# A change to a kernel

A Trainium2 kernel in raw Bass. Each change is traced through the code before it is run; then its result is given, and at the end why.

## The inputs

From the reference program:

~~~python
kernel_name = 'mk_xattn_seq_d2_seqx_r8_bd6df9'
~~~

The reference program's inputs, by name, type and shape:

~~~text
x: float32 [4, 256, 256]
ctx_2048: float32 [4, 512, 256]
L0_xattn_w_q: float32 [256, 256]
L0_xattn_w_k: float32 [256, 256]
L0_xattn_w_v: float32 [256, 256]
L0_xattn_w_o: float32 [256, 256]
L0_xattn_alpha: float32 []
L1_xattn_ln1_scale: float32 [256]
L1_xattn_ln1_offset: float32 [256]
L1_xattn_wq1: float32 [256, 2048]
L1_xattn_bq1: float32 [2048]
L1_xattn_wk1: float32 [256, 2048]
L1_xattn_bk1: float32 [2048]
L1_xattn_wv1: float32 [256, 2048]
L1_xattn_bv1: float32 [2048]
L1_xattn_wo1: float32 [2048, 256]
L1_xattn_bo1: float32 [256]
L1_xattn_bias_k1: float32 [1, 1, 16, 128]
L1_xattn_bias_v1: float32 [1, 1, 16, 128]
L1_xattn_ln2_scale: float32 [256]
L1_xattn_ln2_offset: float32 [256]
L1_xattn_wq2: float32 [256, 2048]
L1_xattn_bq2: float32 [2048]
L1_xattn_wk2: float32 [256, 2048]
L1_xattn_bk2: float32 [2048]
L1_xattn_wv2: float32 [256, 2048]
L1_xattn_bv2: float32 [2048]
L1_xattn_wo2: float32 [2048, 256]
L1_xattn_bo2: float32 [256]
L1_xattn_bias_k2: float32 [1, 1, 16, 128]
L1_xattn_bias_v2: float32 [1, 1, 16, 128]
L1_xattn_ln_mlp_scale: float32 [256]
L1_xattn_ln_mlp_offset: float32 [256]
L1_xattn_w_fc1: float32 [256, 1024]
L1_xattn_b_fc1: float32 [1024]
L1_xattn_w_fc2: float32 [1024, 256]
L1_xattn_b_fc2: float32 [256]
~~~

## The kernel

This version passes the check below. Parts that the changes do not touch are left out, as marked.

~~~python
from contextlib import ExitStack
import concourse.bass as bass
from concourse import mybir
F32 = mybir.dt.float32
F32R = mybir.dt.float32r
ALU = mybir.AluOpType
ACT = mybir.ActivationFunctionType
AX_X = mybir.AxisListType.X
P = 128
B, LQ, D = 4, 256, 256
T = 512
HEADS, DH = 16, 128
F = 1024
QT = LQ // P
DC = D // P
# ... lines 16 to 19 left out
UNITS = 2 * B
EPS = 1e-5
# ... lines 22 to 24 left out
HI, LO = 0, 1
PASSES = ((HI, LO), (LO, HI), (HI, HI))
# ... lines 27 to 31 left out
    second = ["xT1", "cT10", "cT11", "G1"]
    slots = []
    for b in range(B):
        ahead = [f"xT{b+2}", f"cT{b+2}0", f"cT{b+2}1", f"G{b+2}"] if b < B - 2 else []
        slots.append((["vec", "WoT", "N"] if b == 0 else []) + ahead + [[], ["K0", "K1"], ["Va", "Vb", "RA0"], ["RA1", "RA2"]][b])
    tail = ["Q", "RA3", "RB0"]
    return first, second, slots, tail, first + second + sum(slots, []) + tail
def xattn_kernel(nc, A):
    first_fills, second_fills, slot_fills, tail_fills, fill_order = startup_fills()
    FILL = {name: n for n, name in enumerate(fill_order)}
    NF0 = len(fill_order)
    MLP_FILL = NF0 + 2 * 5 * B * PAIRS - 5
    def unit(l, r, k):
        return r * UNITS + (B + UNITS * PAIRS * l + k)
# ... lines 46 to 53 stand in the diff
    LAST_AT = [LOOP_AT[l] + PER_PAIR[l] * (PAIRS - 1) for l in range(2)]
    def use0(what):
        return USES0.index(what)
    def use_last(l, what):
        return LAST_AT[l] + LAST[l].index(what)
    def use_out(l, r, b):
        if isinstance(r, int) and r == PAIRS - 1:
            return use_last(l, f"out{b}")
        return r * PER_PAIR[l] + (LOOP_AT[l] + (b + 1 if l == 0 and b else b))
    def use_ra(r):
        return use_last(0, "ra") if isinstance(r, int) else r * PER_PAIR[0] + (LOOP_AT[0] + 1)
    USES = LAST_AT[1] + len(LAST[1])
    with ExitStack() as ctx:
        def sb(name, shape, dt=F32):
            return ctx.enter_context(nc.sbuf_tensor(name, shape, dt))
        def ps(name, shape):
            return ctx.enter_context(nc.psum_tensor(name, shape, F32))
        def sem(name):
            return ctx.enter_context(nc.semaphore(name))
        scores = ps("scores", [P, QT, T])
        probsT_ps = ps("probsT_ps", [P, TC, LQ])
        proj = [ps(f"proj{i}", [P, 512]) for i in range(2)]
        mix_ps = ps("mix_ps", [P, 512])
        out_ps = ps("out_ps", [P, 512])
        cT = sb("cT", [P, 2, DC, B * T], F32R)
        hT = sb("hT", [P, 2, DC, B * LQ], F32R)
        wS = sb("wS", [P, 2, 4, DC, PW], F32R)
        kT = sb("kT", [P, 2, 2, T], F32R)
        qT = sb("qT", [P, 2, 2, LQ], F32R)
        vS = sb("vS", [P, 2, 2, TC, PW], F32R)
        probsT = sb("probsT", [P, 2, TC, LQ], F32R)
        mixT = sb("mixT", [P, 2, 2, LQ], F32R)
# ... lines 86 to 92 left out
        gS = sb("gS", [P, 2, DC, LQ], F32R)
        rS = sb("rS", [P, 2, 2, D], F32R)
        wbS = sb("wbS", [P, 2, 2, DC, HEADS], F32R)
        pbT = sb("pbT", [P, 2, LQ], F32R)
# ... lines 97 to 107 left out
        h_full = sb("h_full", [P, DC, LQ])
# ... lines 109 to 118 left out
        wb_full = sb("wb_full", [P, 2, DC, HEADS])
        rt_raw = sb("rt_raw", [P, 2, 2, DC, HEADS])
        rt = sb("rt", [P, DC, P])
        r_full = sb("r_full", [P, D])
        wb_two = sb("wb_two", [P, DC, 2])
        p_pair = sb("p_pair", [P, B * QT, 2])
        act_bias = sb("act_bias", [P, 2, 2])
        nsb = sb("nsb", [P, B * QT, HEADS])
        mx = sb("mx", [P, QT])
        shift = sb("shift", [P, QT])
        z = sb("z", [P, QT])
        eb = sb("eb", [P, QT])
        zsum = sb("zsum", [P, QT])
        rz = sb("rz", [P, QT])
# ... lines 133 to 139 stand in the diff
        d_x = sem("d_x")
        d_vec = sem("d_vec")
        d_small = sem("d_small")
        d_wq, d_wo, d_bk = sem("d_ck_wq"), sem("d_ck_wo"), sem("d_ck_bk")
        d_w = [sem(f"d_w_{n}") for n in "kqvo"]
        d_out = sem("d_out")
        fill_done, fill_hi, fill_lo = sem("fill_done"), sem("fill_hi"), sem("fill_lo")
        scores_done, max_ready, shift_ready, exp_done = sem("scores_done"), sem("max_ready"), sem("shift_ready"), sem("exp_done")
        act_bias_ready, eb_ready, zsum_ready, rz_ready, norm_done = sem("act_bias_ready"), sem("eb_ready"), sem("zsum_ready"), sem("rz_ready"), sem("norm_done")
        pt_done, pt_hi, pt_lo = sem("pt_done"), sem("pt_hi"), sem("pt_lo")
        mix_done, mix_hi, mix_lo = sem("mix_done"), sem("mix_hi"), sem("mix_lo")
        out_done, out_free = sem("out_done"), sem("out_free")
        w_ready = [sem(f"w_ready_{n}") for n in "kqvo"]
        split_hi = [sem(f"split_hi_{n}") for n in "kqvo"]
        w0_hi, w0_ready = sem("w0_hi"), sem("w0_ready")
# ... lines 155 to 161 stand in the diff
        mlp_hi, mlp_ready = sem("mlp_hi"), sem("mlp_ready")
        down_done, result_ready = sem("down_done"), sem("result_ready")
        w0_dram = [A["L0_xattn_w_k"], A["L0_xattn_w_q"], A["L0_xattn_w_v"], A["L0_xattn_w_o"]]
        def stage_dram(l, name):
            return A[f"L1_xattn_{name}{l + 1}"]
        def pair_dram(l, w, r):
            if w == WO:
                v = stage_dram(l, "wo").rearrange("(h d) n -> d h n", d=DH)
                return v[:, bass.ds(r * 2, 2), :]
            v = stage_dram(l, {WK: "wk", WQ: "wq", WV: "wv"}[w]).rearrange("(c p) n -> p c n", p=P)
            return v[:, :, bass.ds(r * PW, PW)]
        block = ctx.enter_context(nc.Block())
        @block.sync
        def _(sp):
# ... lines 176 to 255 left out
            sp.dma_start(w2_raw, A["L1_xattn_w_fc2"].rearrange("(c p) n -> p c n", p=P)).then_inc(d_w0[1], 16)
            out_dram = A["out"].rearrange("b (t p) d -> b p t d", p=P)
            for b in range(B):
                sp.wait_ge(result_ready, b + 1)
                sp.dma_start(out_dram[b], x[:, QT * b:QT * (b + 1), :]).then_inc(d_out, 16)
            sp.wait_ge(d_out, 16 * B)
        @block.gpsimd
        def _(pool):
            links = [0]
            def link(ins):
                links[0] += 1
                ins.then_inc(pool_chain, 1)
                pool.wait_ge(pool_chain, links[0])
            nc.gpsimd.memset(vec_raw[:], 0.0).then_inc(consts_ready, 1)
# ... lines 270 to 275 stand in the diff
            nc.gpsimd.memset(p_bias[:, :, 0:1], 1.0).then_inc(consts_ready, 1)
            def split(hi, lo, raw, hi_sem, hi_count, done_sem):
                one = ones[:, 0:1].rearrange("p (a b) -> p a b", a=1).broadcast_to(raw.shape)
                nc.gpsimd.tensor_tensor(hi, raw, one, ALU.mult).then_inc(hi_sem, 1)
                pool.wait_ge(hi_sem, hi_count)
                nc.gpsimd.tensor_tensor(lo, raw, hi.bitcast(F32), ALU.subtract).then_inc(done_sem, 1)
            def split_ctx(b):
                pool.wait_ge(nat_hi, b + 1)
                nc.gpsimd.tensor_tensor(nat[:, b % 2, LO], nat_raw[:, b % 2], nat[:, b % 2, HI].bitcast(F32), ALU.subtract).then_inc(nat_ready, 1)
            def split_w(w, l, r, used=None):
                pool.wait_ge(d_w[w], r * 16 + 16 * (PAIRS * l + 1))
                if used:
                    pool.wait_ge(*used)
                split(wS[:, HI, w], wS[:, LO, w], w_raw[:, w], split_hi[w], r + (PAIRS * l + 1), w_ready[w])
            split_ctx(0)
            split_ctx(1)
            for w in (WK, WV, WQ):
# ... lines 293 to 298 stand in the diff
                for t in range(QT):
                    pool.wait_ge(rz_ready, u * 2 + (t + 1 - 2 * B))
# ... lines 301 to 314 stand in the diff
                        split_w(WK, *nxt, used=(fill_done, step_fill(l, r, 3, 2) + 1))
# ... lines 316 to 328 stand in the diff
            split(w1S[:, HI], w1S[:, LO], w1_raw, mlp_hi, 1, mlp_ready)
            pool.wait_ge(d_w0[1], 32)
            split(w2S[:, HI], w2S[:, LO], w2_raw, mlp_hi, 2, mlp_ready)
        @block.scalar
        def _(act):
            def hi_copy(f, dst, src):
                act.wait_ge(fill_done, f + 1)
                return nc.scalar.activation(dst, src, ACT.Copy)
            def hi_biased(f, l, r, dst_src_row):
                act.wait_ge(fill_done, f + 1)
                act.wait_ge(act_bias_ready, r + (PAIRS * l + 1))
                for dst, src, (which, h) in dst_src_row:
                    ins = nc.scalar.activation(dst, src, ACT.Identity, bias=act_bias[:, which, h:h + 1])
# ... lines 342 to 345 left out
            def startup_fill(name):
# ... lines 347 to 352 left out
                elif name == "M":
                    ins = hi_copy(f, mS[:, HI], halves)
                elif name[:2] == "xT":
                    ins = hi_copy(f, hT[:, HI, :, b * LQ:(b + 1) * LQ], halves)
                elif name[:2] == "cT":
                    ins = hi_copy(f, cT[:, HI, int(name[3]), b * T:(b + 1) * T], pj[:])
                elif name == "WoT":
                    ins = hi_copy(f, w0S[:, HI, WO], halves)
                elif name == "N":
                    ins = hi_copy(f, nS[:, HI], halves)
                elif name[0] == "G":
                    ins = hi_copy(f, gS[:, HI], halves)
                elif name[:2] == "RA":
# ... lines 366 to 368 left out
                elif name[:2] == "RB":
# ... lines 370 to 373 left out
            def step_fill_hi(f, kind, l, r, b, bank):
                pj = proj[bank]
                if kind in (0, 2):
                    h = kind // 2
                    ins = hi_biased(f, l, r, [(kT[:, HI, h], pj[:], (1, h))])
                elif kind == 1:
                    ins = hi_biased(f, l, r, [(qT[:, HI, h], pj[:, h * LQ:(h + 1) * LQ], (0, h)) for h in range(2)])
                else:
                    c = 2 * (kind - 3)
                    ins = hi_copy(f, vS[:, HI, b % 2, c:c + 2], pj[:].rearrange("p (c n) -> p c n", c=2))
                ins.then_inc(fill_hi, 1)
            def probsT_hi(u):
                for j in range(2):
                    act.wait_ge(pt_done, u * 2 + (j + 1))
                    nc.scalar.activation(probsT[:, HI, 2 * j:2 * j + 2], probsT_ps[:, 2 * j:2 * j + 2], ACT.Copy).then_inc(pt_hi, 1)
            def mix_hi_copy(u, dst, src):
                act.wait_ge(mix_done, u + 1)
                nc.scalar.activation(dst, src, ACT.Copy).then_inc(mix_hi, 1)
            def exps0(b):
                act.wait_ge(shift_ready, b + 1)
                for t in range(QT):
                    nc.scalar.activation(probs[:, t], scores[:, t], ACT.Exp, bias=shift[:, t:t + 1], scale=SCALE0,
                                         accum_out=z[:, t:t + 1]).then_inc(exp_done, 1)
            def exps(l, r, k, between=lambda: None):
                b, h = k // 2, k % 2
                act.wait_ge(shift_ready, unit(l, r, k) + 1)
                def tile_exp(t):
                    nc.scalar.activation(probs[:, t], scores[:, t], ACT.Exp, bias=shift[:, t:t + 1], scale=SCALE,
                                         accum_out=z[:, t:t + 1]).then_inc(exp_done, 1)
                tile_exp(0)
                between()
                for t in range(QT):
                    ins = nc.scalar.activation(eb[:, t:t + 1], nsb[:, QT * b + t, bass.ds(r * 2 + h, 1)], ACT.Exp,
# ... lines 407 to 415 stand in the diff
                    act.wait_ge(hT_ready, n)
                g, o = (LN_G, LN_O) if l < 2 else (FC1_B + FC, FC1_B + FC + DC)
                src = out_ps[:].rearrange("p (c q) -> p c q", c=DC)
# ... lines 419 to 425 stand in the diff
                    act.wait_ge(mix_done, b - 1)
                nc.scalar.activation(nat[:, b % 2, HI], nat_raw[:, b % 2], ACT.Copy).then_inc(nat_hi, 1)
            def w0_copy(w):
                act.wait_ge(d_w0[w], 16)
                nc.scalar.activation(w0S[:, HI, w], w_raw[:, w], ACT.Copy).then_inc(w0_hi, 1)
            ctx_hi(0)
            w0_copy(WQ)
            w0_copy(WK)
            for name in first_fills:
                startup_fill(name)
            for name in second_fills:
                startup_fill(name)
            w0_copy(WV)
            exps0(0)
            ctx_hi(1)
            for b in range(B):
                probsT_hi(b)
                if b < B - 1:
                    exps0(b + 1)
                if b in (1, 2):
                    ctx_hi(b + 1)
                for name in slot_fills[b]:
                    startup_fill(name)
                    if name == "vec":
                        act.wait_ge(fill_hi, FILL["vec"] + 1)
                        pair_bias(0, 0)
# ... lines 452 to 458 stand in the diff
            ln_full(B - 1, use0(f"lnT{B-1}"), 0)
            startup_fill("RB0")
            def body(l, r, nxt):
                last = isinstance(r, int)
                for k in range(UNITS):
                    b, h = k // 2, k % 2
                    u = unit(l, r, k)
                    to = (l, r, b + 1) if b < B - 1 else (nxt + (0,) if nxt else None)
                    after = (l, r, k + 1) if k < UNITS - 1 else (nxt + (0,) if nxt else None)
                    def fill(kind):
# ... lines 469 to 483 stand in the diff
                    else:
                        if last and b:
                            ln_full(4 * (l + 1) + b - 1, use_last(l, f"lnT{b - 1}"), l + 1)
                        fill(3)
                        if after:
                            exps(*after, between=mix_out)
                        else:
                            mix_out()
                        fill(4)
                    if nxt and k == 5:
                        pair_bias(*nxt)
            for l in range(2):
# ... lines 496 to 502 stand in the diff
                    n = half * FC + f
                    act.wait_ge(fill_done, MLP_FILL + n + 1)
                    if n >= 2:
                        act.wait_ge(fill_lo, MLP_FILL + n - 1)
                    nc.scalar.activation(gelu_full[:, n % 2], proj[(MLP_FILL + n) % 2][:], ACT.Gelu,
                                         bias=vecT[:, 0, FC1_B + f:FC1_B + f + 1]).then_inc(fill_hi, 1)
        @block.vector
        def _(dve):
            links = [0]
            def link(ins):
                links[0] += 1
                ins.then_inc(chain, 1)
                dve.wait_ge(chain, links[0])
            def lo_sub(f, dst, src, hi, bias=None):
                dve.wait_ge(fill_hi, f + 1)
                if bias is None:
                    return nc.vector.tensor_tensor(dst, src, hi.bitcast(F32), ALU.subtract)
                return nc.vector.scalar_tensor_tensor(dst, src, bias, hi.bitcast(F32), ALU.add, ALU.subtract)
            def split(hi, lo, full):
                link(nc.vector.tensor_copy(hi, full))
                return nc.vector.tensor_tensor(lo, full, hi.bitcast(F32), ALU.subtract)
            def startup_fill(name):
# ... lines 525 to 528 left out
                if name == "vec":
                    dve.wait_ge(fill_hi, f + 1)
                    for l in range(2):
                        v = vecT[:, l]
                        nc.vector.tensor_copy(vt2[:, l, :, 0], v[:, BV:BV + HEADS])
                        nc.vector.tensor_tensor(vt2[:, l, :, 1], v[:, BIAS_V:BIAS_V + HEADS], v[:, BV:BV + HEADS], ALU.subtract)
                        ins = nc.vector.tensor_tensor(bqk[:, l], v[:, BQ:BQ + HEADS], v[:, BIAS_K:BIAS_K + HEADS], ALU.mult)
                elif name == "M":
                    ins = lo_sub(f, mS[:, LO], halves, mS[:, HI])
                elif name[:2] == "xT":
                    ins = lo_sub(f, hT[:, LO, :, b * LQ:(b + 1) * LQ], halves, hT[:, HI, :, b * LQ:(b + 1) * LQ])
                elif name[:2] == "cT":
                    c = int(name[3])
                    ins = lo_sub(f, cT[:, LO, c, b * T:(b + 1) * T], pj[:], cT[:, HI, c, b * T:(b + 1) * T])
                elif name == "WoT":
                    ins = lo_sub(f, w0S[:, LO, WO], halves, w0S[:, HI, WO])
                elif name == "N":
                    ins = lo_sub(f, nS[:, LO], halves, nS[:, HI])
                elif name[0] == "G":
                    ins = lo_sub(f, gS[:, LO], halves, gS[:, HI])
                elif name[:2] == "RA":
# ... lines 550 to 553 left out
                elif name[:2] == "RB":
# ... lines 555 to 559 left out
            def wb_chunk(c):
# ... lines 561 to 564 left out
                link(ins)
                nc.vector.reduce_sum(wb_full[:, 0, :, c * CHUNK_H:(c + 1) * CHUNK_H],
                                     ck_wq[:].rearrange("p c (h k) -> p c h k", k=DH), AX_X).then_inc(wb_used, 1)
                if c == CHUNKS - 1:
                    dve.wait_ge(wb_used, c + 1)
                    split(wbS[:, HI, 0], wbS[:, LO, 0], wb_full[:, 0]).then_inc(wb_ready, 1)
# ... lines 571 to 580 left out
            def ra_pair(r):
# ... lines 582 to 585 left out
                ins.then_inc(out_free, 1)
# ... lines 587 to 590 left out
            def r_split(l):
                dve.wait_ge(d_small, 64)
                link(nc.vector.tensor_tensor(r_full[0:1, :], r_full[0:1, :], bo_row[0:1, l, :], ALU.add))
                return split(rS[:, HI, l], rS[:, LO, l], r_full[:])
            def step_fill_lo(f, kind, l, r, b, bank):
                pj = proj[bank]
                if kind in (0, 2):
                    h = kind // 2
                    ins = lo_sub(f, kT[:, LO, h], pj[:], kT[:, HI, h], vecT[:, l, bass.ds(r * 2 + (BK + h), 1)])
                elif kind == 1:
                    for h in range(2):
                        ins = lo_sub(f, qT[:, LO, h], pj[:, h * LQ:(h + 1) * LQ], qT[:, HI, h], vecT[:, l, bass.ds(r * 2 + (BQ + h), 1)])
                else:
                    c = 2 * (kind - 3)
                    ins = lo_sub(f, vS[:, LO, b % 2, c:c + 2], pj[:].rearrange("p (c n) -> p c n", c=2), vS[:, HI, b % 2, c:c + 2])
                ins.then_inc(fill_lo, 1)
            def probsT_lo(u):
                for j in range(2):
                    dve.wait_ge(pt_hi, u * 2 + (j + 1))
                    nc.vector.tensor_tensor(probsT[:, LO, 2 * j:2 * j + 2], probsT_ps[:, 2 * j:2 * j + 2],
                                            probsT[:, HI, 2 * j:2 * j + 2].bitcast(F32), ALU.subtract).then_inc(pt_lo, 1)
            def mix_lo_sub(u, dst, src, hi):
                dve.wait_ge(mix_hi, u + 1)
                nc.vector.tensor_tensor(dst, src, hi.bitcast(F32), ALU.subtract).then_inc(mix_lo, 1)
# ... lines 615 to 628 left out
            def sums(l, r, k):
                u = unit(l, r, k)
                dve.wait_ge(eb_ready, u - B + 1)
                for t in range(QT):
                    if t:
                        dve.wait_ge(exp_done, u * 2 + 2)
                    nc.vector.tensor_tensor(zsum[:, t:t + 1], z[:, t:t + 1], eb[:, t:t + 1], ALU.add).then_inc(zsum_ready, 1)
                    dve.wait_ge(zsum_ready, u * 2 + (t + 1 - 2 * B))
                    nc.vector.reciprocal(rz[:, t:t + 1], zsum[:, t:t + 1]).then_inc(rz_ready, 1)
            def pair_weights(l, r, b0, b1):
                dve.wait_ge(norm_done, unit(l, r, 2 * b1) - B)
                tiles = slice(QT * b0, QT * b1)
                nc.vector.tensor_tensor(p_bias[:, tiles, bass.ds(r * 2 + 1, 2)], p_pair[:, tiles], p_pair[:, tiles], ALU.max).then_inc(pb_ready, 1)
            def add_out(use, b):
# ... lines 643 to 649 stand in the diff
                link(ins)
# ... lines 651 to 672 stand in the diff
                                        out_ps[:, 0:QT * HEADS].rearrange("p (t h) -> p t h", t=QT),
                                        -SCALE, None, ALU.mult).then_inc(out_free, 1)
            def w0_sub(n, w):
                dve.wait_ge(w0_hi, n + 1)
                nc.vector.tensor_tensor(w0S[:, LO, w], w_raw[:, w], w0S[:, HI, w].bitcast(F32), ALU.subtract).then_inc(w0_ready, 1)
            def sums0(b):
                dve.wait_ge(exp_done, 2 * b + 2)
                link(nc.vector.reciprocal(rz0[:, b], z[:]))
                link(nc.vector.tensor_scalar(rz0[:, b], rz0[:, b], alpha[:], None, ALU.mult))
            w0_sub(0, WQ)
            w0_sub(1, WK)
            for name in first_fills:
                startup_fill(name)
            shift0(0)
            for name in second_fills:
                startup_fill(name)
            w0_sub(2, WV)
            dve.wait_ge(d_small, 16)
            sums0(0)
            for b in range(B):
                if b < B - 1:
                    shift0(b + 1)
                probsT_lo(b)
                if b < B - 1:
                    sums0(b + 1)
                for name in slot_fills[b]:
                    startup_fill(name)
                if b:
# ... lines 701 to 714 stand in the diff
            bias_logits(use0("sb0"), 0)
            shifts(0, 0, 0)
            sums(0, 0, 0)
# ... lines 718 to 724 stand in the diff
            def body(l, r, nxt):
                last = isinstance(r, int)
                for k in range(UNITS):
                    b, h = k // 2, k % 2
                    u = unit(l, r, k)
                    to = (l, r, b + 1) if b < B - 1 else (nxt + (0,) if nxt else None)
# ... lines 731 to 743 stand in the diff
                    if h == 0:
                        fill(0)
                        sums(*after)
                        if l == 0 and k == 2:
                            wb_pair(r)
                            ra_pair(r)
# ... lines 750 to 774 stand in the diff
                add_out(use_out(l, r, B - 1), B - 1)
            for l in range(2):
# ... lines 777 to 786 stand in the diff
                    use = use_last(0, "rb")
                    dve.wait_ge(out_done, use + 1)
                    nc.vector.tensor_copy(r_full[:], out_ps[:, 0:D]).then_inc(out_free, 1)
                    dve.wait_ge(out_free, use + 1)
                    r_split(1).then_inc(r_ready, 1)
            for half in range(2):
                for f in range(FC):
                    n = half * FC + f
                    dve.wait_ge(fill_hi, MLP_FILL + n + 1)
                    link(nc.vector.tensor_copy(gelu_hi[:, f], gelu_full[:, n % 2]))
                    nc.vector.tensor_tensor(gelu_lo[:, f], gelu_full[:, n % 2], gelu_hi[:, f].bitcast(F32), ALU.subtract).then_inc(fill_lo, 1)
                for i in range(2):
                    b = 2 * half + i
                    dve.wait_ge(down_done, b + 1)
                    xb = x[:, QT * b:QT * (b + 1)]
                    bank = (out_ps, mix_ps)[i]
                    nc.vector.tensor_tensor(xb, bank[:].rearrange("p (t n) -> p t n", t=QT), xb, ALU.add).then_inc(result_ready, 1)
        @block.tensor
        def _(pe):
# ... lines 806 to 813 left out
            def fill_bank(f):
                if isinstance(f, int) and f < 2:
                    return
                pe.wait_ge(fill_lo, f - 1)
            def startup_fill(name):
# ... lines 819 to 826 left out
                elif name == "M":
# ... lines 828 to 831 left out
                elif name[:2] == "xT":
# ... lines 833 to 836 left out
                elif name[:2] == "cT":
# ... lines 838 to 841 left out
                elif name == "WoT":
# ... lines 843 to 846 left out
                elif name == "N":
# ... lines 848 to 852 left out
                elif name[0] == "G":
                    b = int(name[1])
                    pe.wait_ge(fill_lo, max(FILL["M"], FILL[f"xT{b}"]) + 1)
                    for j in range(DC):
                        ins = product(pj[:, j * LQ:(j + 1) * LQ],
                                      [(lambda s, i=i: mS[:, s, i, j * P:(j + 1) * P], lambda s, i=i: hT[:, s, i, b * LQ:(b + 1) * LQ]) for i in range(DC)])
                elif name[:2] == "RA":
# ... lines 860 to 865 left out
                elif name[:2] == "RB":
# ... lines 867 to 872 left out
            def step_fill_mm(f, kind, l, r, b, bank, wait=True):
# ... lines 874 to 883 left out
                elif kind == 1:
                    for h in range(2):
                        ins = product(pj[:, h * LQ:(h + 1) * LQ],
                                      [(lambda s, c=c: wS[:, s, WQ, c, h * DH:(h + 1) * DH], lambda s, c=c: hT[:, s, c, b * LQ:(b + 1) * LQ]) for c in range(DC)])
# ... lines 888 to 901 left out
            def transposes(u):
                for j in range(2):
                    if not (isinstance(u, int) and u == 0):
# ... lines 905 to 909 left out
            def mix(l, r, k, ready):
                b, h = k // 2, k % 2
                u = unit(l, r, k)
                pe.wait_ge(mix_lo, u)
                if ready is not None:
                    pe.wait_ge(fill_lo, ready + 1)
                n = 0
                for c in range(TC):
                    if c % 2 == 0:
                        pe.wait_ge(pt_lo, u * 2 + (c // 2 + 1))
                    for s, t in PASSES:
                        ins = nc.tensor.matmul(mix_ps[:, 0:LQ], vS[:, s, b % 2, c, h * DH:(h + 1) * DH], probsT[:, t, c],
                                               start=(n == 0), stop=(n == 3 * TC - 1))
                        n += 1
                ins.then_inc(mix_done, 1)
            def step_out(l, r, b):
                last = isinstance(r, int)
# ... lines 927 to 929 left out
                use = use_out(l, r, b)
                pe.wait_ge(out_free, use)
                for t in range(QT):
                    terms = [(lambda s, h=h: mixT[:, s, h, t * P:(t + 1) * P], lambda s, h=h: wS[:, s, WO, h]) for h in range(2)]
                    if last:
# ... lines 935 to 939 left out
            def ln_transposes(n, use):
                pe.wait_ge(xn_ready, n + 1)
                pe.wait_ge(out_free, use)
# ... lines 943 to 946 left out
            def bias_logits(n, use, l, b):
                pe.wait_ge(hT_ready, n + 1)
                pe.wait_ge(out_free, use)
                pe.wait_ge(wb_ready, l + 1)
                for t in range(QT):
                    out = out_ps[:, t * HEADS:(t + 1) * HEADS]
                    i = 0
                    for c in range(DC):
                        for s, s2 in PASSES:
                            nc.tensor.matmul(out, hT[:, s, c, b * LQ + t * P:b * LQ + (t + 1) * P], wbS[:, s2, l, c], start=(i == 0), stop=False)
                            i += 1
                    ins = nc.tensor.matmul(out, ones[:], bqk[:, l], start=False, stop=True)
                ins.then_inc(out_done, 1)
# ... lines 960 to 973 left out
            for b in range(B):
# ... lines 975 to 984 left out
                for i in range(DC):
                    ins = product(mix_ps[:, i * LQ:(i + 1) * LQ],
                                  [(lambda s, c=c: nat[:, b % 2, s, c, i * P:(i + 1) * P], lambda s, c=c: probsT[:, s, c]) for c in range(TC)])
                ins.then_inc(mix_done, 1)
                if b:
                    ln_transposes(b - 1, use0(f"lnT{b-1}"))
                pe.wait_ge(mix_lo, b + 1)
                pe.wait_ge(fill_lo, FILL["N"] + 1)
                if b:
                    pe.wait_ge(out_free, use0(f"delta{b}"))
                for t in range(QT):
                    ins = product(out_ps[:, t * D:(t + 1) * D],
                                  [(lambda s, i=i: mixT[:, s, i, t * P:(t + 1) * P], lambda s, i=i: nS[:, s, i]) for i in range(DC)])
                ins.then_inc(out_done, 1)
            pe.wait_ge(hT_ready, 1)
            startup_fill("Q")
            bias_logits(0, use0("sb0"), 0, 0)
            unit_scores(0, 0, 0, FILL["Q"])
            startup_fill("RA3")
            bias_logits(1, use0("sb1"), 0, 1)
            bias_logits(2, use0("sb2"), 0, 2)
            ln_transposes(B - 1, use0(f"lnT{B-1}"))
            startup_fill("RB0")
            bias_logits(3, use0("sb3"), 0, 3)
            def ra_pair(r):
                pe.wait_ge(out_free, use_ra(r))
# ... lines 1011 to 1017 left out
            def body(l, r, nxt):
                last = isinstance(r, int)
                for k in range(UNITS):
                    b, h = k // 2, k % 2
                    u = unit(l, r, k)
                    to = (l, r, b + 1) if b < B - 1 else (nxt + (0,) if nxt else None)
                    after = (l, r, k + 1) if k < UNITS - 1 else (nxt + (0,) if nxt else None)
                    if h == 0 and after:
                        unit_scores(*after, step_fill(l, r, b, 2))
                    pe.wait_ge(norm_done, u - B + 1)
                    transposes(u)
                    if h == 1 and after:
                        unit_scores(*after, step_fill(l, r, b + 1, 1))
                    def fill(kind):
                        if to:
                            step_fill_mm(step_fill(l, r, b + 1, kind), kind, *to, (NF0 + 5 * b + kind) % 2)
                    if h == 0:
                        fill(0)
# ... lines 1036 to 1056 stand in the diff
                with pe.Fori(0, PAIRS - 1) as r:
# ... lines 1058 to 1063 stand in the diff
                    pe.wait_ge(rt_ready, 2)
                    pe.wait_ge(out_free, use_last(0, "rb"))
                    for c in range(DC):
                        ins = nc.tensor.transpose(out_ps[:, c * P:(c + 1) * P], rt[:, c], ident[:])
                    ins.then_inc(out_done, 1)
            for half in range(2):
                for f in range(FC):
                    n = half * FC + f
                    fill_bank(MLP_FILL + n)
                    if n == 0:
                        pe.wait_ge(mlp_ready, 1)
                    if f == 0:
                        pe.wait_ge(hT_ready, 8 + 2 * half + 2)
                    ins = product(proj[(MLP_FILL + n) % 2][:],
                                  [(lambda s, c=c: w1S[:, s, c, f * P:(f + 1) * P], lambda s, c=c: hT[:, s, c, half * 2 * LQ:(half + 1) * 2 * LQ]) for c in range(DC)])
# ... lines 1079 to 1082 left out
                if half == 0:
                    pe.wait_ge(out_free, USES)
                for i in range(2):
# ... lines 1086 to 1089 left out
                    for t in range(QT):
                        q0 = i * LQ + t * P
                        ins = product((out_ps, mix_ps)[i][:, t * D:(t + 1) * D],
# ... lines 1093 to 1098 left out
def kernel(**inputs):
# ... lines 1100 to 1111 left out
    aps["out"] = nc.dram_tensor("out_0_dram", (B, LQ, D), _mybir.dt.float32, kind="ExternalOutput").ap()
# ... lines 1113 to 1115 left out
~~~

## The check

Each version is built for the chip and then run in the instruction-level simulator with its race detector on. The run must end, and the outputs must be finite and agree with the reference within bounds. A version can fail by a data race, a semaphore race, a deadlock, NaN or inf, wrong values, a read of memory that it has not written, or a refusal by the build. The simulator fills memory that was never written with NaN and refuses most reads of bytes that still belong to an earlier tile.

## Change 1, to the kernel above

~~~diff
--- before.py
+++ after.py
@@ -46,8 +46,8 @@
     def step_fill(l, r, b, f):
         return r * (5 * B) + (NF0 + 5 * B * PAIRS * l + 5 * b + f - 5)
     USES0 = ["delta0", "lnT0", "delta1", "lnT1", "delta2", "lnT2", "delta3", "sb0", "sb1", "sb2", "lnT3", "sb3"]
-    LAST = [["pbT0", "out0", "ra", "lnT0", "sb0", "pbT1", "out1", "lnT1", "sb1", "pbT2", "out2", "lnT2", "sb2",
-             "pbT3", "out3", "lnT3", "sb3", "rb"],
+    LAST = [["pbT0", "out0", "ra", "lnT0", "pbT1", "out1", "sb0", "lnT1", "pbT2", "out2", "sb1", "lnT2",
+             "pbT3", "out3", "sb2", "lnT3", "sb3", "rb"],
             ["pbT0", "out0", "lnT0", "pbT1", "out1", "lnT1", "pbT2", "out2", "lnT2", "pbT3", "out3", "lnT3"]]
     PER_PAIR = [B + 1, B]
     LOOP_AT = [len(USES0), len(USES0) + PER_PAIR[0] * (PAIRS - 1) + len(LAST[0])]
@@ -133,7 +133,8 @@
         rz0 = sb("rz0", [P, B, QT])
         bn = sb("bn", [P, QT, 6])
         mv = sb("mv", [P, QT, 2])
-        std = sb("std", [P, QT])
+        var = sb("var", [P, QT])
+        minus_half = sb("minus_half", [P, QT])
         rstd = sb("rstd", [P, QT])
         d_w0 = [sem(f"d_w0_{i}") for i in range(4)]
         d_nat = [sem(f"d_nat{i}") for i in range(2)]
@@ -155,7 +156,7 @@
         nat_hi, nat_ready = sem("nat_hi"), sem("nat_ready")
         consts_ready = sem("consts_ready")
         pool_chain, chain = sem("pool_chain"), sem("dve_chain")
-        var_ready, std_ready, xn_ready, h_full_ready, hT_ready = (sem(n) for n in ("var_ready", "std_ready", "xn_ready", "h_full_ready", "hT_ready"))
+        var_ready, rstd_ready, xn_ready, hT_ready = (sem(n) for n in ("var_ready", "rstd_ready", "xn_ready", "hT_ready"))
         nsb_ready, pb_ready, pbT_hi, pbT_ready = sem("nsb_ready"), sem("pb_ready"), sem("pbT_hi"), sem("pbT_ready")
         vec_ready, rt_ready, wb_used, wb_ready = sem("vec_ready"), sem("rt_ready"), sem("wb_used"), sem("wb_ready")
         wb_products, wb_pairs, r_ready = sem("wb_products"), sem("wb_pairs"), sem("r_ready")
@@ -270,6 +271,7 @@
             link(nc.gpsimd.memset(ident[:], 0.0))
             nc.gpsimd.affine_select(out=ident[:], in_=ident[:], compare_op=ALU.not_equal, fill=1.0, base=0,
                                     pattern=[[-1, P]], channel_multiplier=1).then_inc(consts_ready, 1)
+            nc.gpsimd.memset(minus_half[:], -0.5)
             nc.gpsimd.memset(ones[:], 1.0).then_inc(consts_ready, 1)
             nc.gpsimd.memset(rt[:], 0.0).then_inc(consts_ready, 1)
             link(nc.gpsimd.memset(p_bias[:], 0.0))
@@ -293,6 +295,9 @@
                 split_w(w, 0, 0)
             split_ctx(2)
             split_ctx(3)
+            def ln_rstd(n):
+                pool.wait_ge(var_ready, n + 1)
+                nc.gpsimd.tensor_tensor(rstd[:], var[:], minus_half[:], ALU.pow).then_inc(rstd_ready, 1)
             def normalise(l, r, k):
                 b, h = k // 2, k % 2
                 u = unit(l, r, k)
@@ -301,14 +306,12 @@
                     nc.gpsimd.tensor_tensor(p_pair[:, QT * b + t, h:h + 1], eb[:, t:t + 1], rz[:, t:t + 1], ALU.mult)
                     ins = nc.gpsimd.tensor_scalar(probs[:, t], probs[:, t], rz[:, t:t + 1], 1.0, ALU.mult, ALU.mult)
                 ins.then_inc(norm_done, 1)
+            for b in range(B):
+                ln_rstd(b)
             normalise(0, 0, 0)
             def body(l, r, nxt):
                 for k in range(UNITS):
                     b = k // 2
-                    if k < UNITS - 1:
-                        normalise(l, r, k + 1)
-                    elif nxt:
-                        normalise(nxt[0], nxt[1], 0)
                     if k == 0:
                         split_w(WO, l, r, used=(out_done, use_last(l, "pbT0") if isinstance(r, int) else use_out(l, r, 0)))
                     if nxt and k == 5:
@@ -316,13 +319,21 @@
                         split_w(WQ, *nxt)
                     if nxt and k == 6:
                         split_w(WV, *nxt, used=(fill_done, step_fill(l, r, 3, 4) + 1))
+                    if isinstance(r, int) and b and k % 2 == 0:
+                        ln_rstd(4 * (l + 1) + b - 1)
+                    if k < UNITS - 1:
+                        normalise(l, r, k + 1)
+                    elif nxt:
+                        normalise(nxt[0], nxt[1], 0)
             def layer(l):
                 with pool.Fori(0, PAIRS - 1) as r:
                     body(l, r, (l, r + 1))
             layer(0)
             body(0, PAIRS - 1, (1, 0))
+            ln_rstd(4 + B - 1)
             layer(1)
             body(1, PAIRS - 1, None)
+            ln_rstd(8 + B - 1)
             w1_raw = w_raw[:].rearrange("p w c n -> p (w c n)").rearrange("p (c f) -> p c f", c=DC)
             w2_raw = nat_raw[:].rearrange("p n c d -> p (n c) d")
             pool.wait_ge(d_w0[0], 32)
@@ -407,9 +418,6 @@
                                                bias=shift[:, t:t + 1], scale=-1.0)
                 ins.then_inc(eb_ready, 1)
                 tile_exp(1)
-            def ln_std(n):
-                act.wait_ge(var_ready, n + 1)
-                nc.scalar.activation(std[:], rstd[:], ACT.Sqrt).then_inc(std_ready, 1)
             def ln_full(n, use, l):
                 act.wait_ge(out_done, use + 1)
                 if n:
@@ -419,7 +427,7 @@
                 for c in range(DC):
                     ins = nc.scalar.activation(h_full[:, c], src[:, c], ACT.Identity, bias=vecT[:, l % 2, o + c:o + c + 1],
                                                scale=vecT[:, l % 2, g + c:g + c + 1])
-                ins.then_inc(h_full_ready, 1)
+                ins.then_inc(out_free, 1)
             def ctx_hi(b):
                 act.wait_ge(d_nat[b % 2], 16 * (b // 2 + 1))
                 if b >= 2:
@@ -452,7 +460,6 @@
                 mix_hi_copy(b, mixT[:, HI], mix_ps[:].rearrange("p (c q) -> p c q", c=DC))
                 if b:
                     ln_full(b - 1, use0(f"lnT{b-1}"), 0)
-                ln_std(b)
             startup_fill("Q")
             exps(0, 0, 0)
             startup_fill("RA3")
@@ -469,15 +476,13 @@
                         if to:
                             step_fill_hi(step_fill(l, r, b + 1, kind), kind, *to, (NF0 + 5 * b + kind) % 2)
                     def mix_out():
+                        mix_hi_copy(u, mixT[:, HI, h], mix_ps[:, 0:LQ])
                         if last and h == 1:
                             act.wait_ge(out_done, use_last(l, f"pbT{b}") + 1)
                             nc.scalar.activation(pbT[:, HI], out_ps[:, 0:LQ], ACT.Copy).then_inc(pbT_hi, 1)
-                        mix_hi_copy(u, mixT[:, HI, h], mix_ps[:, 0:LQ])
                     probsT_hi(u)
                     if h == 0:
                         exps(l, r, k + 1, between=lambda: fill(0))
-                        if last and b:
-                            ln_std(4 * (l + 1) + b - 1)
                         fill(1)
                         mix_out()
                         fill(2)
@@ -496,7 +501,6 @@
                 with act.Fori(0, PAIRS - 1) as r:
                     body(l, r, (l, r + 1))
                 body(l, PAIRS - 1, (1, 0) if l == 0 else None)
-                ln_std(4 * (l + 1) + B - 1)
                 ln_full(4 * (l + 1) + B - 1, use_last(l, f"lnT{B - 1}"), l + 1)
             for half in range(2):
                 for f in range(FC):
@@ -643,7 +647,7 @@
                 dve.wait_ge(out_done, use + 1)
                 xb = x[:, QT * b:QT * (b + 1)]
                 nc.vector.tensor_tensor(xb, out_ps[:].rearrange("p (t n) -> p t n", t=QT), xb, ALU.add).then_inc(out_free, 1)
-            def ln_var(use, b):
+            def ln_stats(use, b):
                 dve.wait_ge(out_free, use + 1)
                 for t in range(QT):
                     ins = nc.vector.bn_stats(bn[:, t], x[:, QT * b + t])
@@ -651,22 +655,19 @@
                 for t in range(QT):
                     ins = nc.vector.bn_aggr(mv[:, t], bn[:, t])
                 link(ins)
-                nc.vector.tensor_scalar(rstd[:], mv[:, :, 1], EPS, None, ALU.add).then_inc(var_ready, 1)
+                nc.vector.tensor_scalar(var[:], mv[:, :, 1], EPS, None, ALU.add).then_inc(var_ready, 1)
             def ln_x(n, b, mlp=False):
-                dve.wait_ge(std_ready, n + 1)
-                link(nc.vector.reciprocal(rstd[:], std[:]))
+                dve.wait_ge(rstd_ready, n + 1)
                 for t in range(QT):
                     ins = nc.vector.tensor_scalar(xn[:, t], x[:, QT * b + t], mv[:, t, 0:1], rstd[:, t:t + 1], ALU.subtract, ALU.mult)
                 ins.then_inc(xn_ready, 1)
                 if mlp:
                     for t in range(QT):
                         nc.vector.tensor_tensor(x[:, QT * b + t], x[:, QT * b + t], b2_row[:], ALU.add)
-            def ln_split(n, use, b):
-                dve.wait_ge(h_full_ready, n + 1)
+            def ln_split(use, b):
+                dve.wait_ge(out_free, use + 1)
                 hi, lo = (hT[:, s, :, b * LQ:(b + 1) * LQ] for s in (HI, LO))
-                nc.vector.tensor_copy(hi, h_full[:]).then_inc(out_free, 1)
-                dve.wait_ge(out_free, use + 1)
-                nc.vector.tensor_tensor(lo, h_full[:], hi.bitcast(F32), ALU.subtract).then_inc(hT_ready, 1)
+                split(hi, lo, h_full[:]).then_inc(hT_ready, 1)
             def bias_logits(use, b):
                 dve.wait_ge(out_done, use + 1)
                 nc.vector.tensor_scalar(nsb[:, QT * b:QT * (b + 1)],
@@ -701,14 +702,14 @@
                     wb_chunk(b - 1)
                 mix_lo_sub(b, mixT[:, LO], mix_ps[:].rearrange("p (c q) -> p c q", c=DC), mixT[:, HI])
                 if b:
-                    ln_split(b - 1, use0(f"lnT{b-1}"), b - 1)
+                    ln_split(use0(f"lnT{b-1}"), b - 1)
                 use = use0(f"delta{b}")
                 dve.wait_ge(out_done, use + 1)
                 for t in range(QT):
                     xt = x[:, QT * b + t]
                     ins = nc.vector.scalar_tensor_tensor(xt, out_ps[:, t * D:(t + 1) * D], rz0[:, b, t:t + 1], xt, ALU.mult, ALU.add)
                 ins.then_inc(out_free, 1)
-                ln_var(use, b)
+                ln_stats(use, b)
                 ln_x(b, b)
             startup_fill("Q")
             wb_chunk(CHUNKS - 1)
@@ -718,7 +719,7 @@
             startup_fill("RA3")
             bias_logits(use0("sb1"), 1)
             bias_logits(use0("sb2"), 2)
-            ln_split(B - 1, use0(f"lnT{B-1}"), B - 1)
+            ln_split(use0(f"lnT{B-1}"), B - 1)
             r_columns(0)
             startup_fill("RB0")
             bias_logits(use0("sb3"), 3)
@@ -731,13 +732,13 @@
                     after = (l, r, k + 1) if k < UNITS - 1 else (nxt + (0,) if nxt else None)
                     if h == 0 and b:
                         add_out(use_out(l, r, b - 1), b - 1)
+                        if last:
+                            ln_stats(use_last(l, f"out{b - 1}"), b - 1)
                     if h == 0:
                         shifts(*after)
                     probsT_lo(u)
                     if h == 1 and after:
                         shifts(*after)
-                    if last and h == 0 and b:
-                        ln_var(use_last(l, f"out{b - 1}"), b - 1)
                     def fill(kind):
                         if to:
                             step_fill_lo(step_fill(l, r, b + 1, kind), kind, *to, (NF0 + 5 * b + kind) % 2)
@@ -750,25 +751,25 @@
                             if last:
                                 dve.wait_ge(wb_pairs, PAIRS)
                                 split(wbS[:, HI, 1], wbS[:, LO, 1], wb_full[:, 1]).then_inc(wb_ready, 1)
-                        fill(1)
                         if last and b:
                             ln_x(4 * (l + 1) + b - 1, b - 1, mlp=l == 1)
+                        fill(1)
+                        if last and l == 0 and b >= 2:
+                            bias_logits(use_last(l, f"sb{b - 2}"), b - 2)
                         mix_lo_sub(u, mixT[:, LO, h], mix_ps[:, 0:LQ], mixT[:, HI, h])
                         fill(2)
                     else:
                         if last:
                             if b:
-                                ln_split(4 * (l + 1) + b - 1, use_last(l, f"lnT{b - 1}"), b - 1)
+                                ln_split(use_last(l, f"lnT{b - 1}"), b - 1)
                             pair_weights(l, r, b, b + 1)
                         elif k == UNITS - 1:
                             pair_weights(l, r, 0, B)
                         fill(3)
+                        mix_lo_sub(u, mixT[:, LO, h], mix_ps[:, 0:LQ], mixT[:, HI, h])
                         if last:
-                            if b and l == 0:
-                                bias_logits(use_last(l, f"sb{b - 1}"), b - 1)
                             dve.wait_ge(pbT_hi, B * l + b + 1)
                             nc.vector.tensor_tensor(pbT[:, LO], out_ps[:, 0:LQ], pbT[:, HI].bitcast(F32), ALU.subtract).then_inc(out_free, 1)
-                        mix_lo_sub(u, mixT[:, LO, h], mix_ps[:, 0:LQ], mixT[:, HI, h])
                         if after:
                             sums(*after)
                         fill(4)
@@ -777,10 +778,11 @@
                 with dve.Fori(0, PAIRS - 1) as r:
                     body(l, r, (l, r + 1))
                 body(l, PAIRS - 1, (1, 0) if l == 0 else None)
-                n = 4 * (l + 1) + B - 1
-                ln_var(use_last(l, f"out{B - 1}"), B - 1)
-                ln_x(n, B - 1, mlp=l == 1)
-                ln_split(n, use_last(l, f"lnT{B - 1}"), B - 1)
+                ln_stats(use_last(l, f"out{B - 1}"), B - 1)
+                ln_x(4 * (l + 1) + B - 1, B - 1, mlp=l == 1)
+                if l == 0:
+                    bias_logits(use_last(l, f"sb{B - 2}"), B - 2)
+                ln_split(use_last(l, f"lnT{B - 1}"), B - 1)
                 if l == 0:
                     bias_logits(use_last(l, f"sb{B - 1}"), B - 1)
                     r_columns(1)
@@ -1036,21 +1038,21 @@
                         if l == 0 and k == 2:
                             ra_pair(r)
                         fill(1)
+                        if last and l == 0 and b >= 2:
+                            bias_logits(4 * (l + 1) + b - 2, use_last(l, f"sb{b - 2}"), 1, b - 2)
                         mix(l, r, k, step_fill(l, r, b, 4))
+                        fill(2)
                         if last and b:
                             ln_transposes(4 * (l + 1) + b - 1, use_last(l, f"lnT{b - 1}"))
-                        fill(2)
                     else:
                         fill(3)
+                        mix(l, r, k, None)
                         if last:
-                            if b and l == 0:
-                                bias_logits(4 * (l + 1) + b - 1, use_last(l, f"sb{b - 1}"), 1, b - 1)
                             pe.wait_ge(out_free, use_last(l, f"pbT{b}"))
                             pe.wait_ge(pb_ready, (PAIRS - 1 + B) * l + PAIRS + b)
                             for t in range(QT):
                                 ins = nc.tensor.transpose(out_ps[:, t * P:(t + 1) * P], p_bias[:, QT * b + t], ident[:])
                             ins.then_inc(out_done, 1)
-                        mix(l, r, k, None)
                         fill(4)
                         step_out(l, r, b)
             for l in range(2):
@@ -1058,6 +1060,8 @@
                     body(l, r, (l, r + 1))
                 body(l, PAIRS - 1, (1, 0) if l == 0 else None)
                 n = 4 * (l + 1) + B - 1
+                if l == 0:
+                    bias_logits(n - 1, use_last(l, f"sb{B - 2}"), 1, B - 2)
                 ln_transposes(n, use_last(l, f"lnT{B - 1}"))
                 if l == 0:
                     bias_logits(n, use_last(l, f"sb{B - 1}"), 1, B - 1)
~~~

### Trace

1. The diff, hunk by hunk.
 - `LAST[0]` reorders the uses of `out_ps`; it still has 18 entries.
 - `std` becomes `var` and `minus_half`, each [P, QT].
 - Semaphores `std_ready` and `h_full_ready` go; `rstd_ready` comes.
 - Pool: a memset of `minus_half`; a new `ln_rstd` computing `pow` into `rstd`; `ln_rstd(0..3)` after `split_ctx(3)`; in `body`, splits move ahead of `normalise`, and `ln_rstd` is added at even k of a last pair and after each layer.
 - Scalar: `ln_std` goes; `ln_full` increments `out_free`; the `mix_hi_copy` and `pbT` copies swap.
 - Vector: `ln_var` becomes `ln_stats`; `ln_x` waits `rstd_ready`; `ln_split` waits `out_free`; the bias logits, `mix_lo_sub` and `ln_stats` move.
 - Tensor: `bias_logits`, `mix` and `ln_transposes` move to match.

2. Does the new `LAST[0]` agree with the Tensor order? For l=0, r=7 the `out_ps` users are:
 - k=1: pbT0, out0. k=2: `ra_pair`, then lnT0.
 - k=3: pbT1, out1. k=4: sb0 (b=2), lnT1.
 - k=5: pbT2, out2. k=6: sb1, lnT2.
 - k=7: pbT3, out3. After the body: sb2, lnT3, sb3, then the `rt` transposes (rb).
 This is the list as written, entry for entry. "pbT0" stays at 0 and "ra" at 2, so `use_ra` and the `split_w(WO)` count do not move.

3. Is each use still freed once? For lnT the increment was on the Vector copy; now it is `ins.then_inc(out_free, 1)` in `ln_full`, on the second activation, after the reads of `out_ps`. Vector waits `dve.wait_ge(out_free, use + 1)` before reading `h_full`. The next `out_ps` user waits for the same count, so Scalar's and Vector's increments are separated by Tensor uses. Overwriting `h_full` is still held by `act.wait_ge(hT_ready, n)`, and `split` puts that increment on its last read. This closes.

4. Operands of `ln_rstd`: all three tensors are SBUF, which GpSimd may use. `minus_half` is written by the Pool memset, before any read. Each core handles its own 16 partitions in both instructions, so the cross-core hazard the Trainium skill describes for consecutive Pool instructions does not arise. `var` is written by Vector with `then_inc(var_ready, 1)`, and Pool waits `n + 1`. Whether `ALU.pow` on two tensors is accepted on that engine, the Trainium skill does not say.

5. Reuse of `var` and `rstd`: Vector writes `var` for n+1 only after `ln_x(n)` waited `rstd_ready` n+1, so Pool has finished reading the old value. Pool writes `rstd` for n+1 only after `var_ready` n+2, which Vector gives after `ln_x(n)` in its queue. Vector is a strict FIFO with a flush between operations, and the linked `bn_stats` and `bn_aggr` waits lie between. No fault is seen here.

6. Startup is where Pool becomes part of the layer norm. Pool's order there is `split_ctx(0)`, `split_ctx(1)`, the three weight splits, `split_ctx(2)`, `split_ctx(3)`, then `for b in range(B): ln_rstd(b)`. Previously nothing waited on Pool for the norm; Scalar's `ln_std(b)` served it inside iteration b. Does anything ahead of `ln_rstd(0)` on Pool need `ln_rstd(0)`?
 - `split_ctx(2)` runs `pool.wait_ge(nat_hi, b + 1)`, that is `nat_hi` ≥ 3.
 - The printed increment of `nat_hi` is in `ctx_hi`. Scalar calls `ctx_hi(0)`, then `ctx_hi(1)` after `exps0(0)`. These two give 2.
 - The third is at `if b in (1, 2): ctx_hi(b + 1)`, so in iteration b=1, behind `probsT_hi(1)` and `exps0(2)`.
 - `exps0(2)` begins with `act.wait_ge(shift_ready, b + 1)`, which is `shift_ready` ≥ 3.

7. Who gives that third shift? Vector calls `shift0(0)` between the startup fills, `shift0(1)` in iteration 0 and `shift0(2)` at the head of iteration 1. The body of `shift0` is left out, but its place in the queue and the per-b counts of `exps0` are printed. Vector's iteration 0 ends with `ln_stats(use, b)` and `ln_x(b, b)`. `ln_x(0, 0)` starts with `dve.wait_ge(rstd_ready, n + 1)`, that is `rstd_ready` ≥ 1. Its printed increment is in `ln_rstd`, on Pool, and `rstd_ready` is a name this change creates.

8. The cycle with numbers: Pool stands at `split_ctx(2)`, needing `nat_hi` 3 and having 2. Scalar stands in iteration 1 no later than `exps0(2)`, needing `shift_ready` 3 and having 2. Vector stands at `ln_x(0, 0)`, needing `rstd_ready` 1 and having 0. Pool would give that only after `split_ctx(2)` and `split_ctx(3)`.
 Can a queue step past its wait? These waits are in each engine's own stream, and the skill calls Scalar, Vector and GpSimd queues strict FIFO. No schedule lets `ln_rstd(0)` run ahead.

9. Is there a second cycle if `split_ctx(2)` were met? `split_ctx(3)` needs `nat_hi` 4, from `ctx_hi(3)` in Scalar's iteration 2. Ahead of it in iteration 1 stands `ln_full(0, ...)`, waiting on `out_done` for lnT0. Tensor's `ln_transposes(0, ...)` waits `pe.wait_ge(xn_ready, n + 1)`, given by `ln_x(0)`, which again waits for `ln_rstd(0)`. The second cycle is independent of the omitted `shift0` text.

10. Remaining Pool moves, in the main loop. WO at k=0, r=0, l=0 waits `out_done` ≥ 12, all of `USES0`, ahead of unit 1's normalisation; Tensor's sb3 precedes its body and needs only `ln_rstd(3)`. WK at k=5 needs the b=3 kind-2 fill, which Tensor issues at k=4 with unit 4 normalised. WV at k=6 needs kind 4, issued at k=5 with unit 5 normalised. `ln_rstd(4)` at k=2 needs out0 from k=1, while units 1 and 2 are already normalised. These close, but the run does not reach them.

11. Weighing: the reordered uses, the freed bank and the reuse of `var` and `rstd` hold. The one uncertainty that could be met earlier is acceptance of `pow` at the build. The startup cycle Pool → Vector → Scalar → Pool is certain on every schedule. The forecast is a deadlock: Vector waiting on `rstd_ready`, Scalar on `shift_ready`, Pool on `nat_hi`, with Tensor stopping behind them.

Verdict before the run: it deadlocks (chance of passing: 2 in 100).

### Result

The version deadlocked.

~~~text
DeadlockException: Deadlock detected!
simulate(): machine quiescent with 27 timeline(s) still parked — deadlock:
  core 0 I-2066: parked on SemWait { wait: SyncWait { sync_type: semaphore, id: 153, ant_name: Some("rstd_ready"), wait_mode: sem_ge_imm, wait_value: Some(1), wait_reg: None }, receive_overhead_ns: 7 }
  core 0 I-249: parked on SemWait { wait: SyncWait { sync_type: semaphore, id: 147, ant_name: Some("nat_hi"), wait_mode: sem_ge_imm, wait_value: Some(3), wait_reg: None }, receive_overhead_ns: 35 }
[cut]
~~~

## Trying a fix

Steps 6 to 9 found it: `rstd_ready` 1 is Vector's wait in `ln_x(0, 0)`, `nat_hi` 3 Pool's in `split_ctx(2)`; the list is cut there. Each `ln_rstd(b)` must precede `split_ctx(b + 2)`, which opens both cycles without altering any wait.

~~~diff
--- before.py
+++ after.py
@@ -294,6 +294,4 @@
             for w in (WK, WV, WQ):
                 split_w(w, 0, 0)
-            split_ctx(2)
-            split_ctx(3)
             def ln_rstd(n):
                 pool.wait_ge(var_ready, n + 1)
@@ -309,4 +307,6 @@
             for b in range(B):
                 ln_rstd(b)
+                if b < B - 2:
+                    split_ctx(b + 2)
             normalise(0, 0, 0)
             def body(l, r, nxt):
~~~

Pool now gives `rstd_ready` 1 before it needs `nat_hi` 3, and `rstd_ready` 2 before `nat_hi` 4; context blocks 2 and 3 are wanted only in later iterations. All counts stay as they were. The parked wait shows that the weight splits ahead were passed. The risk lies in left-out lines and in the last pairs, where a second fault may have been hidden, though the printed orders agree there. Chance of passing: 88 in 100.

The patched version passed the check.

The pass confirms that `ln_rstd(b)` ahead of `split_ctx(b + 2)` cures the deadlock, startup and main loop together; the patched version was not run on a chip. By the traced order both placements are needed, though neither was run alone; no wait changes and no part of the change is given up. The order inside `shift0` remains a reading of left-out lines. The moved uses of `out_ps` were not tested hunk by hunk. The printed code shows no other place to mend.

## Why change 1 failed

The rule is the code's: a wait that can be met only through a later instruction of the same stream, directly or by way of other engines, never ends. Before the change Scalar's `ln_std(b)` and Vector's reciprocal served the norm, so no step of the norm stood in Pool's stream behind `split_ctx(2)`. The semaphore waits would hang a chip too; not run.

The trace in hindsight. Steps 7 and 8 decided it, and the two printed waits match them. Step 7's increment of `shift_ready` rests on the left-out body of `shift0`. Step 9's second cycle, through `split_ctx(3)`, is absent from the patched version, where `ln_rstd(1)` stands before it and `ln_rstd(0)` earlier still. The doubt in step 4 about `ALU.pow` is settled for the build and simulator, since the patched version keeps that line and passes; on a chip it is not run. The pass agrees with steps 2, 3, 5 and 10 in the simulator, without testing any of them alone.

To carry over. When a step of a dependency chain moves to another engine, list the waits already ahead of it in that engine's stream and trace whether any of them needs the moved step's own result.
